# Rescheduling the attention gate (gate matmuls on the PE and their tanh on ACT) to a different stage of the first software pipeline

A Trainium2 kernel in raw Bass, reviewed for correctness before it was run.

## The reference

~~~python
import numpy as np
import jax
import jax.numpy as jnp
def _softmax(x, axis=-1):
    return jax.nn.softmax(x, axis=axis)
def _gelu(x):
    return jax.nn.gelu(x, approximate=True)
def _silu(x):
    return jax.nn.silu(x)
def _sigmoid(x):
    return jax.nn.sigmoid(x)
def _layernorm(x, axis=-1, eps=1e-05):
    m = jnp.mean(x, axis=axis, keepdims=True)
    v = jnp.var(x, axis=axis, keepdims=True)
    return (x - m) / jnp.sqrt(v + eps)
def _scatter_add(tgt, idx, src, axis=0):
    return tgt.at[idx].add(src)
def _segment_sum(src, seg, n):
    return jax.ops.segment_sum(src, seg, n)
kernel_name = 'mk_xattn_ffn_d1_seqx_r8_a43367'
def setup_inputs(seed: int=0):
    np.random.seed(seed)
    _w = jnp.asarray
    def _rec_inputs():
        import jax
        import jax.numpy as jnp
        _rk = jax.random.key(seed)
        x = 7.22e-05 + 1 * jax.random.normal(jax.random.fold_in(_rk, 1), (64, 128, 128), jnp.float32)
        _lenS = 128 - jax.random.randint(jax.random.fold_in(_rk, 7), (64,), 0, max(1, 128 // 4) + 1, jnp.int32)
        _lenS2 = 77 - jax.random.randint(jax.random.fold_in(_rk, 8), (64,), 0, max(1, 77 // 4) + 1, jnp.int32)
        _ctx_1024P = jax.random.normal(jax.random.fold_in(_rk, 11), (64, 16, 128), jnp.float32)
        _ctx_1024c = jax.random.dirichlet(jax.random.fold_in(_rk, 511), 0.3 * jnp.ones((16,), jnp.float32), (64, 77))
        _ctx_1024t = jnp.einsum('bsk,bkd->bsd', _ctx_1024c, _ctx_1024P)
        _ctx_1024t = _ctx_1024t * jax.lax.rsqrt(jnp.mean(jnp.square(_ctx_1024t)) + 1e-12) * 0.953939
        ctx_1024 = 0.00191187 + 0.999416 * (_ctx_1024t + 0.3 * jax.random.normal(jax.random.fold_in(_rk, 611), (64, 77, 128), jnp.float32))
        return (x, ctx_1024)
    x, ctx_1024 = _rec_inputs()
    def _L0_xattn_setup():
        import jax, jax.numpy as jnp
        import numpy as np
        EPS = 1e-06
        def _rmsnorm(x, w, eps=EPS):
            x32 = x.astype(jnp.float32)
            var = jnp.mean(x32 * x32, axis=-1, keepdims=True)
            return (x32 * jax.lax.rsqrt(var + eps)).astype(x.dtype) * w
        key = jax.random.key(seed)
        ks = jax.random.split(key, 6)
        B, S, K, H = (4, 256, 64, 128)
        return {'hidden_states': jax.random.normal(ks[0], (B, S, H), jnp.float32), 'memory_state': jax.random.normal(ks[1], (B, K, H), jnp.float32), 'q_w': jax.random.normal(ks[2], (H, H), jnp.float32) * (1.0 / np.sqrt(H)), 'k_w': jax.random.normal(ks[3], (H, H), jnp.float32) * (1.0 / np.sqrt(H)), 'norm_w': jnp.ones((H,), jnp.float32), 'gate_w': jax.random.normal(ks[4], (H, H), jnp.float32) * 0.02, 'gate_b': jnp.zeros((H,), jnp.float32)}
    _L0_xattn_all = _L0_xattn_setup()
    _L0_xattn_in = {k: v for k, v in _L0_xattn_all.items() if k in ('q_w', 'k_w', 'norm_w', 'gate_w', 'gate_b')}
    del _L0_xattn_all
    def _L0_ffn_setup():
        import jax, jax.numpy as jnp
        import numpy as np
        D = 128
        E = 8
        H = 256
        TOP_K = 2
        ALPHA = 0.5
        LN_EPS = 1e-05
        def _experts_all(x, W1, b1, W2, b2):
            h = jax.nn.relu(jnp.einsum('bld,edh->eblh', x, W1) + b1[:, None, None, :])
            return jnp.einsum('eblh,ehd->ebld', h, W2) + b2[:, None, None, :]
        def _selected_expert(x, expert_idx, W1, b1, W2, b2):
            oh = jax.nn.one_hot(expert_idx, E, dtype=x.dtype)
            return jnp.einsum('ebld,ble->bld', _experts_all(x, W1, b1, W2, b2), oh)
        def _layer_norm(x, gamma, beta):
            mu = jnp.mean(x, axis=-1, keepdims=True)
            var = jnp.mean(jnp.square(x - mu), axis=-1, keepdims=True)
            return (x - mu) * jax.lax.rsqrt(var + LN_EPS) * gamma + beta
        key = jax.random.key(seed)
        ks = jax.random.split(key, 8)
        x = jax.random.normal(ks[0], (2, 256, D), dtype=jnp.float32)
        gate_W = jax.random.normal(ks[1], (D, E), dtype=jnp.float32) * 0.02
        gate_b = jnp.zeros((E,), dtype=jnp.float32)
        W1 = jax.random.normal(ks[2], (E, D, H), dtype=jnp.float32) * 0.02
        b1 = jnp.zeros((E, H), dtype=jnp.float32)
        W2 = jax.random.normal(ks[3], (E, H, D), dtype=jnp.float32) * 0.02
        b2 = jnp.zeros((E, D), dtype=jnp.float32)
        ln_gamma = jnp.ones((D,), dtype=jnp.float32)
        ln_beta = jnp.zeros((D,), dtype=jnp.float32)
        return {'x': x, 'gate_W': gate_W, 'gate_b': gate_b, 'W1': W1, 'b1': b1, 'W2': W2, 'b2': b2, 'ln_gamma': ln_gamma, 'ln_beta': ln_beta}
    _L0_ffn_all = _L0_ffn_setup()
    _L0_ffn_in = {k: v for k, v in _L0_ffn_all.items() if k in ('gate_W', 'gate_b', 'W1', 'b1', 'W2', 'b2', 'ln_gamma', 'ln_beta')}
    del _L0_ffn_all
    return {'x': x, 'ctx_1024': ctx_1024, 'L0_xattn_q_w': _L0_xattn_in['q_w'], 'L0_xattn_k_w': _L0_xattn_in['k_w'], 'L0_xattn_norm_w': _L0_xattn_in['norm_w'], 'L0_xattn_gate_w': _L0_xattn_in['gate_w'], 'L0_xattn_gate_b': _L0_xattn_in['gate_b'], 'L0_ffn_gate_W': _L0_ffn_in['gate_W'], 'L0_ffn_gate_b': _L0_ffn_in['gate_b'], 'L0_ffn_W1': _L0_ffn_in['W1'], 'L0_ffn_b1': _L0_ffn_in['b1'], 'L0_ffn_W2': _L0_ffn_in['W2'], 'L0_ffn_b2': _L0_ffn_in['b2'], 'L0_ffn_ln_gamma': _L0_ffn_in['ln_gamma'], 'L0_ffn_ln_beta': _L0_ffn_in['ln_beta']}
def reference(x, ctx_1024, L0_xattn_q_w, L0_xattn_k_w, L0_xattn_norm_w, L0_xattn_gate_w, L0_xattn_gate_b, L0_ffn_gate_W, L0_ffn_gate_b, L0_ffn_W1, L0_ffn_b1, L0_ffn_W2, L0_ffn_b2, L0_ffn_ln_gamma, L0_ffn_ln_beta):
    import jax
    import jax.numpy as jnp
    def _L0_xattn_ref(hidden_states, memory_state, q_w, k_w, norm_w, gate_w, gate_b):
        import jax, jax.numpy as jnp
        import numpy as np
        EPS = 1e-06
        def _rmsnorm(x, w, eps=EPS):
            x32 = x.astype(jnp.float32)
            var = jnp.mean(x32 * x32, axis=-1, keepdims=True)
            return (x32 * jax.lax.rsqrt(var + eps)).astype(x.dtype) * w
        B, S, H = hidden_states.shape
        K = memory_state.shape[1]
        scale = 1.0 / np.sqrt(H)
        normed = _rmsnorm(hidden_states, norm_w)
        v_pool = jnp.concatenate([normed, memory_state], axis=1)
        q = jnp.einsum('bsh,oh->bso', normed, q_w)
        k = jnp.einsum('bth,oh->bto', v_pool, k_w)
        logits = jnp.einsum('bsd,btd->bst', q, k) * scale
        local = jnp.tril(jnp.ones((S, S), bool))
        mask = jnp.concatenate([local, jnp.ones((S, K), bool)], axis=1)
        logits = jnp.where(mask[None], logits, -jnp.inf)
        attn = jax.nn.softmax(logits, axis=-1)
        h_tilde = jnp.einsum('bst,bth->bsh', attn, v_pool)
        alpha = jax.nn.sigmoid(jnp.einsum('bsh,oh->bso', hidden_states, gate_w) + gate_b)
        return (1.0 - alpha) * hidden_states + alpha * h_tilde
    def _L0_ffn_ref(x, gate_W, gate_b, W1, b1, W2, b2, ln_gamma, ln_beta):
        import jax, jax.numpy as jnp
        import numpy as np
        D = 128
        E = 8
        H = 256
        TOP_K = 2
        ALPHA = 0.5
        LN_EPS = 1e-05
        def _experts_all(x, W1, b1, W2, b2):
            h = jax.nn.relu(jnp.einsum('bld,edh->eblh', x, W1) + b1[:, None, None, :])
            return jnp.einsum('eblh,ehd->ebld', h, W2) + b2[:, None, None, :]
        def _selected_expert(x, expert_idx, W1, b1, W2, b2):
            oh = jax.nn.one_hot(expert_idx, E, dtype=x.dtype)
            return jnp.einsum('ebld,ble->bld', _experts_all(x, W1, b1, W2, b2), oh)
        def _layer_norm(x, gamma, beta):
            mu = jnp.mean(x, axis=-1, keepdims=True)
            var = jnp.mean(jnp.square(x - mu), axis=-1, keepdims=True)
            return (x - mu) * jax.lax.rsqrt(var + LN_EPS) * gamma + beta
        residual = x
        gate_logits = jnp.einsum('bld,de->ble', x, gate_W) + gate_b
        gate_weights = jax.nn.softmax(gate_logits, axis=-1)
        topk_vals, topk_idx = jax.lax.top_k(gate_weights, TOP_K)
        boost = jax.lax.stop_gradient(x)
        outs = []
        for i in range(TOP_K):
            eo = _selected_expert(boost, topk_idx[:, :, i], W1, b1, W2, b2)
            outs.append(eo)
            if i < TOP_K - 1:
                boost = boost + ALPHA * jax.lax.stop_gradient(eo)
        fused = sum((topk_vals[:, :, i:i + 1] * outs[i] for i in range(TOP_K)))
        return _layer_norm(residual + fused, ln_gamma, ln_beta)
    x = x + _L0_xattn_ref(_layernorm(x, axis=-1), ctx_1024, L0_xattn_q_w, L0_xattn_k_w, L0_xattn_norm_w, L0_xattn_gate_w, L0_xattn_gate_b)
    x = x + _L0_ffn_ref(_layernorm(x, axis=-1), L0_ffn_gate_W, L0_ffn_gate_b, L0_ffn_W1, L0_ffn_b1, L0_ffn_W2, L0_ffn_b2, L0_ffn_ln_gamma, L0_ffn_ln_beta)
    return x
_drawn_inputs = setup_inputs
def setup_inputs(seed=0):
    import zlib
    import numpy as np
    out = dict(_drawn_inputs(seed))
    spreads = {'L0_xattn_norm_w': (1.0, 0.6),
     'L0_xattn_gate_b': (0.0, 0.477),
     'L0_ffn_gate_b': (0.0, 0.8),
     'L0_ffn_b1': (0.0, 0.8),
     'L0_ffn_b2': (0.0, 0.8),
     'L0_ffn_ln_gamma': (1.0, 0.2),
     'L0_ffn_ln_beta': (0.0, 0.1)}
    factors = {'L0_ffn_gate_W': 6.209, 'L0_ffn_W1': 8.0, 'L0_ffn_W2': 8.0}
    for name, (base, spread) in spreads.items():
        noise = np.random.default_rng([zlib.crc32(name.encode()), seed]).standard_normal(out[name].shape)
        drawn = base * np.exp(spread * noise) if base else spread * noise
        out[name] = jnp.asarray(drawn.astype(out[name].dtype))
    for name, factor in factors.items():
        out[name] = (out[name] * factor).astype(out[name].dtype)
    return out
~~~

## The kernel before

This version passed the check below.

Parts that the change does not touch are left out, as marked.

~~~python
from contextlib import ExitStack
import concourse.bass as bass
from concourse import mybir
F32 = mybir.dt.float32
BF16 = mybir.dt.bfloat16
U32 = mybir.dt.uint32
I32 = mybir.dt.int32
ALU = mybir.AluOpType
ACT = mybir.ActivationFunctionType
AX_X = mybir.AxisListType.X
B, S, D = 64, 128, 128
SC = 77
E, H = 8, 256
HH = H // 128
G = 2
NP = B // G
CODES = E * E
TILES = 120
T = S + SC
REC = 2 * D + 2
EPS_LN, EPS_RMS = 1e-5, 1e-6
NEG = -1.0e30
UNROLL = 4
TG = 2
UNITS = TILES // TG
BG = 4
PD = 4
RING = 8
ROWS = 4
SKIPPED = 1.0e6
WE = H + HH * D
# ... lines 32 to 46 left out
def program(nc, x, ctx, q_w, k_w, norm_w, gate_w, gate_b, router_w, router_b, W1, b1, W2, b2,
            gamma, beta, out):
    stack = ExitStack()
    with stack:
        def sb(name, shape, dt=F32):
            return stack.enter_context(nc.sbuf_tensor(name, shape, dt))
        def sem(name):
            return stack.enter_context(nc.semaphore(name))
        out_rows = out.rearrange("b s d -> (b s) d")
        records = nc.dram_tensor("records", [B * S, REC], F32).ap()
# ... lines 57 to 173 left out
        def bank(name):
            return stack.enter_context(nc.psum_tensor(name, [128, 512], F32))
# ... lines 176 to 228 left out
        SETUP_LOADS = 2 * G + 2
        parts = nc.dram_tensor("bias_parts", [3, 128 * 25], BF16).ap()
        BIAS = ((0, E * H // 128), (E * H // 128, E * D // 128), (24, 1))
# ... lines 232 to 248 left out
                sp.dma_start(rb_bc[:, g, :], row(router_b)).then_inc(s_w, 16)
                sp.dma_start(beta_bc[:, g, :], row(beta)).then_inc(s_w, 16)
            sp.dma_start(rw[:, :], router_w).then_inc(s_w, 16)
            sp.dma_start(gamma_bc[:, :], row(gamma)).then_inc(s_w, 16)
            sp.wait_ge(V_part, 1)
            for at, n in BIAS[::-1]:
                sp.dma_start(parts[:, 128 * at:128 * (at + n)].rearrange("t (p f) -> p t f", f=n),
                             part0[:, :, at:at + n], allow_slow_non_contiguous=n == 1).then_inc(s_bout, 16)
            sp.wait_ge(s_bout, 48)
            for (at, n), dst in zip(BIAS, (b1s[:, :, :].rearrange("t e h -> t (e h)"),
                                           b2s[:, :, :].rearrange("t e d -> t (e d)"), gbs[:, :])):
                sp.dma_start(dst, parts[:, 128 * at:128 * (at + n)]).then_inc(s_bin, 16)
            def body(i, k, live):
                if 0 in live and not (isinstance(i, int) and i < 2):
                    load(i, k)
                if isinstance(i, int) and i == 4:
                    for e in range(E):
                        sp.dma_start(We[:, e, 0:H], W1[e]).then_inc(s_we, 16)
                        sp.dma_start(We[:, e, H:WE].rearrange("p (s d) -> p s d", s=HH),
                                     W2[e].rearrange("(s p) d -> p s d", p=128)).then_inc(s_we, 16)
                if 7 in live:
                    q, r = i - 7, (k - 7) % 4
                    sp.wait_ge(h1_ready, q + 1)
                    sp.wait_ge(x1b_ready, q + 1)
                    sp.wait_ge(weights_ready, q + 1)
                    sp.dma_start(rec_v[q], rec[:, r, :, :]).then_inc(stored[r], 16)
            skewed(sp, NP, UNROLL, [0, 7], body)
            for r in range(4):
                sp.wait_ge(stored[r], 16 * (NP // 4))
        @block.gpsimd
        def _(pool):
            pool.memset(ident[:, :], 0.0)
            pool.memset(ident_h[:, :], 0.0)
            pool.memset(mask_h[:, :], 0.0)
            pool.memset(before_h[:, :], 0.0)
            pool.memset(rest_h[:, :], 0.0)
            pool.memset(ones_h[:, :], 1.0)
            pool.memset(zeros_h[:, :], 0.0)
            pool.memset(minus_half[:, :], -0.5)
            pool.iota(codes_i[:, :], [[1, 128]], base=0, channel_multiplier=0).then_inc(s_c, 1)
            pool.wait_ge(s_c, 1)
            for m in (ident, ident_h):
                pool.affine_select(out=m[:, :], in_=m[:, :], compare_op=ALU.not_equal, fill=1.0, base=0,
                                   pattern=[[-1, 128]], channel_multiplier=1)
            pool.affine_select(out=mask_h[:, :], in_=mask_h[:, :], compare_op=ALU.is_ge, fill=NEG, base=0,
                               pattern=[[-1, 128]], channel_multiplier=1)
            pool.affine_select(out=before_h[:, :], in_=before_h[:, :], compare_op=ALU.is_ge, fill=1.0, base=0,
                               pattern=[[-1, 128]], channel_multiplier=1)
            pool.affine_select(out=rest_h[:, :], in_=rest_h[:, :], compare_op=ALU.is_gt, fill=1.0, base=0,
                               pattern=[[1, 128]], channel_multiplier=-1)
            pool.tensor_copy(codes_f[:, :], codes_i[:, :]).then_inc(s_c, 1)
            pool.iota(token_i[:, :], [[S, B]], base=1, channel_multiplier=1)
            pool.iota(part_i[:, :], [[0, 1]], base=0, channel_multiplier=1)
            pool.memset(plan[:, :, :, :], 0)
            pool.memset(ones_f[:, :], 1.0).then_inc(s_c, 1)
            def body(i, k, live):
                if 1 in live:
                    q, r, b = i - 1, (k - 1) % 4, (k - 1) % 2
                    if isinstance(q, int) and q == 0:
                        pool.wait_ge(s_norm_w, 16 * G)
                    pool.wait_ge(tokens_normed, q + 1)
                    pool.tensor_tensor(vw[:, r, :, :], normed[:, b, :, :], w_bc[:, :, :], ALU.mult).then_inc(vw_ready, 1)
                if 0 in live:
                    q, b = i, k % 2
                    pool.wait_ge(var_ready, q + 1)
                    pool.tensor_tensor(scale[:, b].rearrange("p a g -> p (a g)"),
                                       var_ab[:, b].rearrange("p a g -> p (a g)"),
                                       minus_half[:, :], ALU.pow).then_inc(scales_ready, 1)
                if 3 in live:
                    q, r, b = i - 3, (k - 3) % 4, (k - 3) % 2
                    pool.wait_ge(gated_ready, q + 1)
                    pool.tensor_tensor(x1[:, b, :, :], gated[:, b, :, :], xh[:, r, :, :], ALU.add).then_inc(x1_ready, 1)
                    if isinstance(q, int) and q == 0:
                        pool.wait_ge(s_w, 16 * SETUP_LOADS)
                    pool.wait_ge(x1_ready, q + 1)
                    if not (isinstance(q, int) and q < 4):
                        pool.wait_ge(stored[r], (q - r) * 4)
                    pool.tensor_tensor(rec[:, r, :, D:2 * D], x1[:, b, :, :], beta_bc[:, :, :], ALU.add).then_inc(x1b_ready, 1)
                    pool.wait_ge(var1_ready, q + 1)
                    pool.tensor_tensor(scale1[:, b, :], var1[:, b, :], minus_half[:, 0:G], ALU.pow).then_inc(scale1_ready, 1)
            skewed(pool, NP, UNROLL, [0, 1, 3], body)
            pool.wait_ge(B_idx, 1)
            for r in range(4):
                pool.wait_ge(stored[r], 16 * (NP // 4))
            def unit(i, k, live):
                if 6 in live:
                    u, b = i - 6, k % 2
                    pool.wait_ge(varz_ready, u + 1)
                    pool.tensor_tensor(scalez[:, b, :], varz[:, b, :], minus_half[:, 0:TG], ALU.pow).then_inc(scalez_ready, 1)
                if 7 in live:
                    u, b = i - 7, (k - 7) % ROWS
                    pool.wait_ge(rows_ready, u + 1)
                    pool.nop(nofuse=True)
                    for g in range(TG):
                        n = (k - 7) % RING * TG + g
                        pool.indirect_dma_start(out_rows, bass.IndirectOffsetOnAxis(ap=scatter_now[:, n:n + 1], axis=0),
                                                row_out[:, b, g, :], None, bounds_check=B * S - 1, oob_is_err=False
                                                ).then_inc(scattered[b * TG + g], 16)
                if 1 in live:
                    u, r = i - 1, (k - 1) % RING
                    pool.wait_ge(gather_cols, u + 1)
                    free(pool, rows_ready, 1, u, RING)
                    pool.nop(nofuse=True)
                    for g in range(TG):
                        n = r * TG + g
                        pool.indirect_dma_start(tok[:, r, g, :], None, records,
                                                bass.IndirectOffsetOnAxis(ap=gather_now[:, n:n + 1], axis=0)
                                                ).then_inc(gathered[n], 16)
            skewed(pool, UNITS, RING, [1, 6, 7], unit)
            for n in range(ROWS * TG):
                pool.wait_ge(scattered[n], 16 * (UNITS // ROWS))
        @block.tensor
        def _(pe):
            pe.wait_ge(s_c, 2)
            pe.matmul(bR[:, 0:G * CODES], ones_h[:, :], zeros_h[:, :], start=True, stop=False, skip_group_check=True)
            pe.wait_ge(s_qkg, 48)
            pe.matmul(bL[:, 0:128], qw[:, :], kw[:, :], start=True, stop=True)
            pe.transpose(bL[:, 128:256], gw[:, :], ident[:, :]).then_inc(s_setup_pe, 1)
            def body(i, k, live):
                first = isinstance(i, int)
                if 1 in live:
                    q, r = i - 1, (k - 1) % 4
                    pe.wait_ge(x_ready[r], (q - r) * 8 + 32)
                    for g in range(G):
                        pe.transpose(bC[:, g * SC:(g + 1) * SC], c_in[:, r, g, :], ident[0:SC, 0:SC])
                    pe.wait_ge(tokens_normed, q + 1)
                    for g in range(G):
                        pe.transpose(bT[:, (G + g) * S:(G + g + 1) * S], h0_half[:, r, g, :], ident[:, :])
                    pe.wait_ge(vw_ready, q + 1)
                    for g in range(G):
                        mm = pe.transpose(bT[:, g * S:(g + 1) * S], vw[:, r, g, :], ident[:, :])
                    mm.then_inc(tokens_transposed, 1)
                if 4 in live:
                    q, r = i - 4, k % 4
                    pe.wait_ge(h1_ready, q + 1)
                    for g in range(G):
                        mm = pe.transpose(bH[:, g * S:(g + 1) * S], rec[:, r, g, 0:D], ident[:, :])
                    mm.then_inc(h1_transposed, 1)
                if 1 in live:
                    q, b = i - 1, (k - 1) % 2
                    if first and q == 0:
                        pe.wait_ge(s_setup_act, 1)
                    pe.wait_ge(tT_ready, q + 1)
                    pe.matmul(bC[:, G * SC:G * SC + G * S], score_m[:, :],
                              tT[:, b, 0, :, :].rearrange("p g s -> p (g s)"), start=True, stop=True).then_inc(scoremix_done, 1)
                    if first and q == 0:
                        pe.wait_ge(s_bin, 48)
                    for g in range(G):
                        pe.matmul(bZ[:, g * D:(g + 1) * D], tT[:, b, 1, g, :], gwT[:, :], start=True, stop=False)
                        mm = pe.matmul(bZ[:, g * D:(g + 1) * D], ones_h[0:3, :], gbs[:, :], start=False, stop=True)
                    mm.then_inc(gate_done, 1)
                if 2 in live:
                    q, b = i - 2, k % 2
                    pe.wait_ge(prob_ready, q + 1)
                    for g in range(G):
                        pe.transpose(bP[:, g * S:(g + 1) * S], prob[:, b, g, 0:S], ident[:, :])
                        mm = pe.transpose(bP[0:SC, (G + g) * S:(G + g + 1) * S], prob[:, b, g, S:T], ident[:, :])
                    mm.then_inc(prob_transposed, 1)
                if 1 in live:
                    q, b = i - 1, (k - 1) % 2
                    pe.wait_ge(cA_ready, q + 1)
                    for g in range(G):
                        A = cA[:, b, G * SC + g * S:G * SC + (g + 1) * S]
                        o = g * 256
                        pe.matmul(bL[:, o:o + S], A, tT[:, b, 0, g, :], start=True, stop=False)
                        pe.matmul(bL[:, o:o + S], ident_h[:, :], mask_h[:, :], start=False, stop=True)
                        mm = pe.matmul(bL[:, o + S:o + T], A, cA[:, b, g * SC:(g + 1) * SC], start=True, stop=True)
                    mm.then_inc(scores_done, 1)
                if 2 in live:
                    q, r, b = i - 2, (k - 2) % 4, k % 2
                    free(pe, diff_ready, 1, q, 1)
                    pe.wait_ge(pT_ready, q + 1)
                    for g in range(G):
                        pe.matmul(bO[:, g * D:(g + 1) * D], pTs[:, b, g, :], vw[:, r, g, :], start=True, stop=False)
                        mm = pe.matmul(bO[:, g * D:(g + 1) * D], pTc[:, b, g, :], c_in[:, r, g, :], start=False, stop=True)
                    mm.then_inc(attended, 1)
                if 6 in live:
                    q = i - 6
                    pe.wait_ge(hotR_ready, q + 1)
                    pair_hot = hot[:, bass.ts(q, G), :].rearrange("p g c -> p (g c)")
                    pe.matmul(bR[:, 0:G * CODES], rest_h[:, :], pair_hot, start=False, stop=False,
                              skip_group_check=True)
                    pe.matmul(bR[:, 0:CODES], ones_h[:, :], pair_hot[:, CODES:2 * CODES], start=False, stop=False,
                              skip_group_check=True).then_inc(rank_base_done, 1)
                if 5 in live:
                    q = i - 5
                    pe.wait_ge(hot_ready, q + 1)
                    pair_hot = hot[:, bass.ts(q, G), :].rearrange("p g c -> p (g c)")
                    pe.matmul(bR[:, 0:G * CODES], before_h[:, :], pair_hot, start=False,
                              stop=False, skip_group_check=True)
                    pe.matmul(bR[:, CODES:2 * CODES], ones_h[:, :], pair_hot[:, 0:CODES], start=False, stop=False,
                              skip_group_check=True).then_inc(rank_done, 1)
                if 4 in live:
                    q, b = i - 4, k % 2
                    pe.wait_ge(h1T_ready, q + 1)
                    for g in range(G):
                        mm = pe.matmul(bO[:, G * D + g * E:G * D + (g + 1) * E], h1T[:, b, g, :], rw[:, :],
                                       start=True, stop=True)
                    mm.then_inc(router_done, 1)
            skewed(pe, NP, UNROLL, [1, 2, 4, 5, 6], body)
            pe.wait_ge(diff_ready, NP)
            def group(i, k):
                pe.wait_ge(B_place, i + 1)
                pe.wait_ge(B_place_act, i + 1)
                for n in range(BG):
                    first, last = (isinstance(i, int) and i == at and n == at * (BG - 1) // (B // BG - 1)
                                   for at in (0, B // BG - 1))
                    mm = pe.matmul(bO[:, 0:TILES], is_place[:, k, n, :], is_tile[:, k, n, :], start=first, stop=last,
                                   skip_group_check=True)
                mm.then_inc(B_free, 1)
            for i in range(PD):
                group(i, i)
            with pe.Fori(1, B // BG // PD - 1) as turn:
                for k in range(PD):
                    group(turn * PD + k, k)
            for i in range(B // BG - PD, B // BG):
                group(i, i % PD)
            pe.wait_ge(B_col, 1)
            pe.matmul(bP[0:1, 0:128], tile_code[:, :], ident[:, :], start=True, stop=True).then_inc(B_row, 1)
            pe.wait_ge(s_we, 16 * 2 * E)
            pe.wait_ge(B_rowdone, 1)
            registers = [pe.alloc_register(f"pe_expert{n}") for n in range(4 * TG)]
            def up(dst, w, xt, e):
                for s in range(HH):
                    pe.matmul(dst[:, s * 128:(s + 1) * 128], w[:, s * 128:(s + 1) * 128], xt, start=True, stop=False)
                    mm = pe.matmul(dst[:, s * 128:(s + 1) * 128], b1s[:, bass.ds(e, 1), s * 128:(s + 1) * 128],
                                   ones_h[0:3, :], start=False, stop=True)
                return mm
            def down(dst, hT, e):
                for s in range(HH):
                    pe.matmul(dst, hT[:, s, :], We[:, bass.ds(e, 1), H + s * D:H + (s + 1) * D], start=s == 0, stop=False)
                return pe.matmul(dst, ones_h[0:3, :], b2s[:, bass.ds(e, 1), :], start=False, stop=True)
            def unit(i, k, live):
                pe.load(registers, plan[0:1, bass.ds(i, 1), :, :].rearrange("p u n g -> p (u n g)"))
                e = [pe.snap(r, min_val=0, max_val=E - 1) for r in registers]
                if 3 in live:
                    u, r = i - 3, (k - 3) % RING
                    for g in range(TG):
                        pe.wait_ge(gathered[r * TG + g], (u - r) * (16 // RING) + 16)
                        mm = pe.transpose(bT[:, g * 128:(g + 1) * 128], tok[:, r, g, 0:D], ident[:, :])
                    mm.then_inc(records_transposed, 1)
                if 4 in live:
                    u, b = i - 4, (k - 4) % 2
                    free(pe, mixed_ready, 1, u, 1)
                    pe.wait_ge(hid1_ready, u + 1)
                    for g in range(TG):
                        mm = down(bP[:, g * D:(g + 1) * D], hid1[:, b, g], e[2 * TG + g])
                    mm.then_inc(out1_done, 1)
                if 3 in live:
                    u, b = i - 3, (k - 3) % 2
                    pe.wait_ge(recordsT_ready, u + 1)
                    for g in range(TG):
                        mm = up(bC[:, g * H:(g + 1) * H], w_up1[:, b, g, :], h1t[:, b, g, :], e[g])
                    mm.then_inc(up1_done, 1)
                if 4 in live:
                    u, b = i - 4, (k - 4) % 2
                    pe.wait_ge(boost_ready, u + 1)
                    for g in range(TG):
                        mm = pe.transpose(bZ[:, g * 128:(g + 1) * 128], boost[:, b, g, :], ident[:, :])
                    mm.then_inc(boostT_done, 1)
                if 5 in live:
                    u, b = i - 5, (k - 5) % 2
                    free(pe, z_ready, TG, u, 1)
                    pe.wait_ge(hid2_ready, u + 1)
                    for g in range(TG):
                        mm = down(bR[:, g * D:(g + 1) * D], hid2[:, b, g], e[3 * TG + g])
                    mm.then_inc(out2_done, 1)
                if 4 in live:
                    u, b = i - 4, (k - 4) % 2
                    pe.wait_ge(boostT_ready, u + 1)
                    for g in range(TG):
                        mm = up(bO[:, g * H:(g + 1) * H], w_up2[:, b, g, :], boostt[:, b, g, :], e[TG + g])
                    mm.then_inc(up2_done, 1)
            skewed(pe, UNITS, RING, [3, 4, 5], unit)
        @block.scalar
        def _(act):
            for dst, src in ((qw, q_w), (kw, k_w), (gw, gate_w)):
                act.dma_start(dst[:, :], src).then_inc(s_qkg, 16)
            def body(i, k, live):
                if isinstance(i, int) and i == 1:
                    act.wait_ge(s_setup_pe, 1)
                    act.activation(score_m[:, :], bL[:, 0:128], ACT.Copy, scale=D ** -0.5)
                    act.activation(gwT[:, :], bL[:, 128:256], ACT.Copy).then_inc(s_setup_act, 1)
                if 4 in live:
                    q, r, b = i - 4, k % 4, k % 2
                    act.wait_ge(shift1_ready, q + 1)
                    for g in range(G):
                        a = act.activation(rec[:, r, g, 0:D], x1[:, b, g, :], ACT.Identity,
                                           bias=shift1[:, b, g:g + 1], scale=scale1[:, b, g:g + 1])
                    a.then_inc(h1_ready, 1)
                if 1 in live:
                    q, b = i - 1, (k - 1) % 2
                    act.wait_ge(tokens_transposed, q + 1)
                    act.activation(tT[:, b].rearrange("p a g s -> p (a g s)"), bT[:, :], ACT.Copy).then_inc(tT_ready, 1)
                if 2 in live:
                    q, b = i - 2, k % 2
                    act.wait_ge(max_ready, q + 1)
                    for g in range(G):
                        a = act.activation(prob[:, b, g, :], bL[:, g * 256:g * 256 + T], ACT.Exp,
                                           bias=negmax[:, b, g:g + 1], accum_out=denom[:, b, g:g + 1])
                    a.then_inc(prob_ready, 1)
                if 4 in live:
                    q, b = i - 4, k % 2
                    act.wait_ge(h1_transposed, q + 1)
                    act.activation(h1T[:, b].rearrange("p g s -> p (g s)"), bH[:, 0:G * S], ACT.Copy).then_inc(h1T_ready, 1)
                if 1 in live:
                    q, b = i - 1, (k - 1) % 2
                    act.wait_ge(scoremix_done, q + 1)
                    act.activation(cA[:, b, :], bC[:, 0:G * SC + G * S], ACT.Copy).then_inc(cA_ready, 1)
                if 2 in live:
                    q, b = i - 2, k % 2
                    act.wait_ge(prob_transposed, q + 1)
                    act.activation(pTs[:, b].rearrange("p g s -> p (g s)"), bP[:, 0:G * S], ACT.Copy, scale=0.5)
                    act.activation(pTc[:, b].rearrange("p g s -> p (g s)"), bP[0:SC, G * S:2 * G * S],
                                   ACT.Copy, scale=0.5).then_inc(pT_ready, 1)
                if 0 in live:
                    q, r, b = i, k, k % 2
                    act.wait_ge(shift_ready, q + 1)
                    for g in range(G):
                        for n, dst in enumerate((normed[:, b, g, :], h0_half[:, r, g, :])):
                            a = act.activation(dst, x_in[:, r, g, :], ACT.Identity,
                                               bias=shift[:, b, n, g:g + 1], scale=scale[:, b, n, g:g + 1])
                    a.then_inc(tokens_normed, 1)
                if 1 in live:
                    q, r = i - 1, (k - 1) % 4
                    act.wait_ge(gate_done, q + 1)
                    act.activation(tanh_z[:, r].rearrange("p g d -> p (g d)"), bZ[:, 0:G * D], ACT.Tanh).then_inc(tanh_ready, 1)
                if 5 in live:
                    q, b = i - 5, (k - 5) % 2
                    act.wait_ge(ldiff_ready, q + 1)
                    act.activation(lexp[:, b].rearrange("p g e -> p (g e)"), ldiff[:, b].rearrange("p g e -> p (g e)"),
                                   ACT.Exp).then_inc(lexp_ready, 1)
            skewed(act, NP, UNROLL, [0, 1, 2, 4, 5], body)
            act.wait_ge(B_rank, 1)
            def group(i, k):
                free(act, B_free, 1, i, PD)
                for n in range(BG - 1):
                    a = act.activation(distance[:, k, n, :], codes_f[:, :], ACT.Square, scale=-1.0,
                                       bias=place[:, bass.ds(i * BG + n, 1)])
                a.then_inc(B_distance, 1)
                act.wait_ge(B_distance, i + 1)
                act.activation(is_place[:, k, 0:BG - 1, :].rearrange("p n c -> p (n c)"),
                               distance[:, k].rearrange("p n c -> p (n c)"), ACT.Relu, scale=-1.0,
                               bias=ones_f[:, 0:1]).then_inc(B_place_act, 1)
            for i in range(PD):
                group(i, i)
            with act.Fori(1, B // BG // PD) as turn:
                for k in range(PD):
                    group(turn * PD + k, k)
            act.wait_ge(s_we, 16 * 2 * E)
            act.wait_ge(B_rowdone, 1)
            registers = [act.alloc_register(f"act_expert{n}") for n in range(2 * TG)]
            def weights(dst, e):
                return act.activation(dst, We[:, bass.ds(e, 1), 0:H], ACT.Copy)
            def unit(i, k, live):
                act.load(registers, plan[0:1, bass.ds(i + 1, 1), 0:2, :].rearrange("p u n g -> p (u n g)"))
                e = [act.snap(r, min_val=0, max_val=E - 1) for r in registers]
                if 3 in live:
                    u, b = i - 3, (k - 3) % 2
                    act.wait_ge(records_transposed, u + 1)
                    act.activation(h1t[:, b].rearrange("p g t -> p (g t)"), bT[:, 0:TG * 128], ACT.Copy).then_inc(recordsT_ready, 1)
                if 2 in live:
                    b = k % 2
                    for g in range(TG):
                        weights(w_up1[:, b, g, :], e[g])
                if 3 in live:
                    u, b = i - 3, (k - 3) % 2
                    act.wait_ge(up1_done, u + 1)
                    act.activation(hid1[:, b].rearrange("p g s t -> p (g s t)"), bC[:, :], ACT.Relu).then_inc(hid1_ready, 1)
                if 4 in live:
                    u, b = i - 4, (k - 4) % 2
                    act.wait_ge(boostT_done, u + 1)
                    act.activation(boostt[:, b].rearrange("p g t -> p (g t)"), bZ[:, 0:TG * 128], ACT.Copy).then_inc(boostT_ready, 1)
                if 3 in live:
                    b = (k - 3) % 2
                    for g in range(TG):
                        weights(w_up2[:, b, g, :], e[TG + g])
                if 4 in live:
                    u, b = i - 4, (k - 4) % 2
                    act.wait_ge(up2_done, u + 1)
                    act.activation(hid2[:, b].rearrange("p g s t -> p (g s t)"), bO[:, :], ACT.Relu).then_inc(hid2_ready, 1)
            skewed(act, UNITS, RING, [2, 3, 4], unit)
        @block.vector
        def _(dve):
            def body(i, k, live):
                if 2 in live:
                    q, b = i - 2, k % 2
                    dve.wait_ge(scores_done, q + 1)
                    dve.tensor_reduce(negmax[:, b, :], bL[:, :].rearrange("p (g t) -> p g t", g=G)[:, :, 0:T],
                                      AX_X, ALU.max, negate=True).then_inc(max_ready, 1)
                if 0 in live:
                    q, r = i, k
                    dve.wait_ge(x_ready[r], (q - r) * 8 + 32)
                    for g in range(G):
                        v = dve.bn_stats(stats[:, g, :], x_in[:, r, g, :])
                    v.then_inc(stats_ready, 1)
                if 4 in live:
                    q, b = i - 4, k % 2
                    dve.wait_ge(scale1_ready, q + 1)
                    dve.scalar_tensor_tensor(shift1[:, b, :], mv1[:, b, :, 0], -1.0, scale1[:, b, :],
                                             ALU.mult, ALU.mult).then_inc(shift1_ready, 1)
                if 1 in live:
                    q, r = i - 1, (k - 1) % 4
                    dve.wait_ge(tokens_normed, q + 1)
                    dve.scalar_tensor_tensor(xh[:, r, :, :], h0_half[:, r, :, :], 2.0, x_in[:, r, :, :],
                                             ALU.mult, ALU.add).then_inc(xh_ready, 1)
                if 5 in live:
                    q = i - 5
                    dve.wait_ge(router_done, q + 1)
                    dve.tensor_tensor(lg[:, :, :], bO[:, G * D:G * D + G * E].rearrange("p (g e) -> p g e", g=G),
                                      rb_bc[:, :, :], ALU.add).then_inc(lg_ready, 1)
                if 0 in live:
                    dve.wait_ge(stats_ready, i + 1)
                    if 3 not in live:
                        dve.nop(nofuse=True)
                if 3 in live:
                    q, b = i - 3, (k - 3) % 2
                    if 0 not in live:
                        dve.wait_ge(prob_ready, q + 1)
                    dve.reciprocal(rden[:, :], denom[:, b, :]).then_inc(rden_ready, 1)
                if 0 in live:
                    q, b = i, k % 2
                    for g in range(G):
                        v = dve.bn_aggr(mv[:, b, g, :], stats[:, g, :])
                    v.then_inc(mv_ready, 1)
                if 6 in live:
                    q = i - 6
                    dve.wait_ge(rank_done, q + 1)
                    dve.tensor_tensor(hotR[:, :, :], bR[:, 0:G * CODES].rearrange("p (g c) -> p g c", g=G),
                                      hot[:, bass.ts(q, G), :], ALU.mult).then_inc(hotR_ready, 1)
                if 0 in live:
                    q, b = i, k % 2
                    dve.wait_ge(mv_ready, q + 1)
                    dve.tensor_scalar(var_ab[:, b, 0, :], mv[:, b, :, 1], 1.0 + EPS_RMS, EPS_RMS * EPS_LN,
                                      ALU.mult, ALU.add)
                    dve.tensor_scalar(var_ab[:, b, 1, :], mv[:, b, :, 1], EPS_LN, 4.0, ALU.add, ALU.mult).then_inc(var_ready, 1)
                if 3 in live:
                    q, r, b = i - 3, (k - 3) % 4, (k - 3) % 2
                    dve.wait_ge(attended, q + 1)
                    dve.wait_ge(rden_ready, q + 1)
                    for g in range(G):
                        v = dve.scalar_tensor_tensor(diff[:, g, :], bO[:, g * D:(g + 1) * D], rden[:, g:g + 1],
                                                     h0_half[:, r, g, :], ALU.mult, ALU.subtract)
                    v.then_inc(diff_ready, 1)
                if 6 in live:
                    q, b = i - 6, k % 2
                    dve.wait_ge(hotR_ready, q + 1)
                    dve.tensor_reduce(rank[:, bass.ts(q, G)], hotR[:, :, :], AX_X, ALU.add).then_inc(rank_ready, 1)
                    dve.wait_ge(lexp_ready, q + 1)
                    dve.tensor_reduce(lsum[:, :], lexp[:, b, :, :], AX_X, ALU.add).then_inc(lsum_ready, 1)
                if 3 in live:
                    q, r, b = i - 3, (k - 3) % 4, (k - 3) % 2
                    dve.wait_ge(diff_ready, q + 1)
                    dve.scalar_tensor_tensor(gated[:, b, :, :], tanh_z[:, r, :, :], 1.0, diff[:, :, :],
                                             ALU.add, ALU.mult).then_inc(gated_ready, 1)
                if 5 in live:
                    q, b = i - 5, (k - 5) % 2
                    dve.wait_ge(lg_ready, q + 1)
                    dve.nop(nofuse=True)
                    for g in range(G):
                        v = dve.max(top[:, g, :], lg[:, g, :])
                    v.then_inc(top_ready, 1)
                if 6 in live:
                    q, r = i - 6, (k - 6) % 4
                    dve.wait_ge(lsum_ready, q + 1)
                    dve.reciprocal(rec[:, r, :, 2 * D:2 * D + 1], lsum[:, :].unsqueeze(2)).then_inc(weight1_ready, 1)
                if 5 in live:
                    q, b = i - 5, (k - 5) % 2
                    dve.wait_ge(top_ready, q + 1)
                    dve.tensor_tensor(ldiff[:, b, :, :], top[:, :, :], top[:, :, 0:1].to_broadcast([128, G, E]),
# ... lines 719 to 891 left out
_INS = ["x", "ctx_1024", "L0_xattn_q_w", "L0_xattn_k_w", "L0_xattn_norm_w", "L0_xattn_gate_w", "L0_xattn_gate_b",
        "L0_ffn_gate_W", "L0_ffn_gate_b", "L0_ffn_W1", "L0_ffn_b1", "L0_ffn_W2", "L0_ffn_b2", "L0_ffn_ln_gamma",
        "L0_ffn_ln_beta"]
_OUTS = [((B, S, D), "float32")]
def kernel(**inputs):
# ... lines 897 to 901 left out
    for name in _INS:
        a = np.ascontiguousarray(inputs[name])
        arrays[f"in_{name}_dram"] = a
        args.append(nc.dram_tensor(f"in_{name}_dram", a.shape, mybir.dt.from_np(a.dtype), kind="ExternalInput").ap())
    for n, (shape, dtype) in enumerate(_OUTS):
        args.append(nc.dram_tensor(f"out_{n}_dram", shape, mybir.dt.from_np(np.dtype(dtype)), kind="ExternalOutput").ap())
# ... lines 908 to 911 left out
~~~

## The change

The gate projection of a token pair and its tanh move from pipeline stage 1 to stage 2 on both engines that run them. The gate result is first needed by the blend in stage 3, so the stage-1 critical path (transposes, score mix, scores) loses work that can wait a trip. The buffers are already deep enough: `tT` holds two pairs, `tanh_z` holds four, and indices are rewritten to `i - 2` and `(k - 2) % 4`. No semaphore is added, and existing waits are meant to carry the ordering.

~~~diff
--- before.py
+++ after.py
@@ -390,8 +390,10 @@
                         pe.wait_ge(s_setup_act, 1)
                     pe.wait_ge(tT_ready, q + 1)
                     pe.matmul(bC[:, G * SC:G * SC + G * S], score_m[:, :],
                               tT[:, b, 0, :, :].rearrange("p g s -> p (g s)"), start=True, stop=True).then_inc(scoremix_done, 1)
+                if 2 in live:
+                    q, b = i - 2, k % 2
                     if first and q == 0:
                         pe.wait_ge(s_bin, 48)
                     for g in range(G):
                         pe.matmul(bZ[:, g * D:(g + 1) * D], tT[:, b, 1, g, :], gwT[:, :], start=True, stop=False)
@@ -568,10 +570,10 @@
                         for n, dst in enumerate((normed[:, b, g, :], h0_half[:, r, g, :])):
                             a = act.activation(dst, x_in[:, r, g, :], ACT.Identity,
                                                bias=shift[:, b, n, g:g + 1], scale=scale[:, b, n, g:g + 1])
                     a.then_inc(tokens_normed, 1)
-                if 1 in live:
-                    q, r = i - 1, (k - 1) % 4
+                if 2 in live:
+                    q, r = i - 2, (k - 2) % 4
                     act.wait_ge(gate_done, q + 1)
                     act.activation(tanh_z[:, r].rearrange("p g d -> p (g d)"), bZ[:, 0:G * D], ACT.Tanh).then_inc(tanh_ready, 1)
                 if 5 in live:
                     q, b = i - 5, (k - 5) % 2
~~~

## The check

The check is the build for the chip, then a run in the instruction-level simulator with its race detector on. The run must end, and the outputs must be finite and agree with the reference within bounds. The ways it can end:

A. it passes
B. a data race: two accesses to the same memory (SBUF, PSUM or DRAM) that nothing orders, a PSUM bank conflict among them
C. a semaphore race: a wait that different increments can meet, or an increment or clear that is not ordered with a wait and can change what the wait sees
D. deadlock or hang: instructions wait on each other for ever, whether the build finds the cycle, the simulator stops, or the run times out
E. NaN or inf turns up in an output or on the way
F. wrong values: finite, but they differ from the reference by more than the check allows
G. a read of memory that was never written or still holds another tile's data, or an access out of bounds
H. the build refuses the kernel: no space, an operand or instruction that the hardware rules do not allow, or a check of the builder such as low-precision accumulation
I. the chip stops the program with an error

## The review, before the run

Notation: pair p; trip i of an engine's `skewed` loop runs stage s on pair i − s. NP = 32.

**`tT[:, b, 1]`, written by ACT, read by the gate matmuls.** ACT writes pair p in trip p+1. The PE waited `tT_ready` ≥ p+1 in its own trip p+1, one trip before the gate now runs. `b = k % 2` equals (k−2) % 2, so the slot is right. Pair p+2 overwrites that slot after `act.wait_ge(tokens_transposed, q + 1)` reaches p+3. That increment comes in PE trip p+3, after the gate in PE trip p+2. Safe.

**`bZ`, PE write against the previous tanh read.** The gate of p+1 runs in PE trip p+3; the tanh of p runs in ACT trip p+2.
- While stage 1 is live, the PE has just waited `tT_ready` ≥ p+3, which comes from ACT trip p+3, after that tanh.
- In trip 33 stage 1 is dead. There `pe.wait_ge(h1_ready, q + 1)` with q = 29 needs ACT trip 33, which follows the tanh of pair 30 in ACT trip 32. Safe.

**Setup operands.** `gwT` is covered by `s_setup_act`, still waited in PE trip 1. `gbs` is covered by `s_bin` ≥ 48, now waited at i = 2, which is still an unrolled integer trip. Safe.

**Counts and deadlock.** `gate_done` gets one increment per pair. In trip i the PE produces pair i−2 and ACT waits for pair i−2. ACT's tanh needs only PE work from the same trip, and the ACT work that this PE work needs is all earlier. No cycle.

**`tanh_z[:, r]`, ACT write against DVE read.** This place deserves the least trust. The reader is `dve.scalar_tensor_tensor(gated[:, b, :, :], tanh_z[:, r, :, :], 1.0, diff[:, :, :],` in DVE trip p+3. The only wait in front of it is `dve.wait_ge(diff_ready, q + 1)`, DVE's own semaphore. `tanh_ready` is incremented, but no wait on it is shown on this path.

The old order was transitive: tanh of p in ACT trip p+1, then `pT_ready` in ACT trip p+2, then `attended` on the PE, then DVE's `attended` wait. Now the tanh sits in ACT trip p+2, after `pT_ready` and after `tokens_normed` of that trip. The Trainium skill's "Trainium Architecture — The Big Picture" says engines synchronize only through semaphores, so another chain is required.

DVE's waits in trip p+3 before the read:
- `scores_done` ≥ p+2, `attended` ≥ p+1, and where live `router_done` and `rank_done`, all come from PE trip p+2. Their ACT inputs (`tT`, `prob`, `cA`, `pT`, `h1T`) all precede the tanh in ACT's body.
- `tokens_normed` ≥ p+3 is attached to the ACT instruction just before the tanh.
- `scale1_ready` comes from Pool and depends on earlier gated pairs.
- `lexp_ready` ≥ p−2, in stage 6, comes from ACT trip p+2 after the tanh. This one does order the pair.

The `lexp_ready` wait exists only when stage 6 is live, from trip 6. Pairs 0, 1 and 2 are read in trips 3, 4 and 5 without it. For pair 0: tanh in ACT trip 2, read in DVE trip 3, strongest ACT edge `tokens_normed` ≥ 3, one instruction too early. The epilogue is covered: for pair 31, trip 34 waits `lexp_ready` ≥ 29.

In time, the tanh probably finishes first, because DVE still runs `xh`, `bn_aggr` and `diff` after `tokens_normed`. Values would then be right, but nothing orders the write and the read. The omitted DVE tail would have to wait on a late ACT semaphore in trips 2 to 4 to close this; stages 0 to 4 show no need for one.

**Reuse of `tanh_z`.** Four slots; pair p+4 is written three trips after the read and behind the DVE-dependent normalisation. Safe.

**Numerics, shapes, build.** Operands and arithmetic are unchanged.

Chances: A 12, B 80, C 1, D 2, E 1, F 2, G 1, H 1, I 0.

Forecast: B

## The result

The version failed with a data race.

~~~text
RaceCondition: Single-core race (core 0)
READ(tanh_z) without proper synchronization with prior op WRITE(tanh_z) which is Activation instruction #26, but this READ is only synchronized with Activation instructions through #25.
Prior Instruction I-5516 : ACT Activation wait:S[gate_done]>=1 out=[dt.float32@tanh_z_set:[[1024, 128], [1, 256]]] in=[dt.float32@bank4_set:[[512, 128], [1, 256]], 0, 1, 0] func=ActivationFunctionType.Tanh  update:S[tanh_ready]++1
Current Instruction I-7031 : DVE TensorScalarPtr wait:S[diff_ready]>=1 out=[dt.float32@gated_set:[[512, 128], [1, 256]]] in=[dt.float32@tanh_z_set:[[1024, 128], [1, 256]], 1, dt.float32@diff_set:[[256, 128], [1, 256]]] op0=AluOpType.add reverse0=False op1=AluOpType.mult reverse1=False apply_transpose=False is_tensor_scalar_addr=False is_scalar_tensor_tensor=True is_tensor_tensor_scan=False negate_second_output=False  update:S[gated_ready]++1
~~~

## The repair

A later version passed the same check. Against the failing version:

~~~diff
--- before.py
+++ after.py
@@ -694,18 +694,19 @@
                     v.then_inc(diff_ready, 1)
                 if 6 in live:
                     q, b = i - 6, k % 2
                     dve.wait_ge(hotR_ready, q + 1)
                     dve.tensor_reduce(rank[:, bass.ts(q, G)], hotR[:, :, :], AX_X, ALU.add).then_inc(rank_ready, 1)
                     dve.wait_ge(lexp_ready, q + 1)
                     dve.tensor_reduce(lsum[:, :], lexp[:, b, :, :], AX_X, ALU.add).then_inc(lsum_ready, 1)
                 if 3 in live:
                     q, r, b = i - 3, (k - 3) % 4, (k - 3) % 2
+                    dve.wait_ge(tanh_ready, q + 1)
                     dve.wait_ge(diff_ready, q + 1)
                     dve.scalar_tensor_tensor(gated[:, b, :, :], tanh_z[:, r, :, :], 1.0, diff[:, :, :],
                                              ALU.add, ALU.mult).then_inc(gated_ready, 1)
                 if 5 in live:
                     q, b = i - 5, (k - 5) % 2
                     dve.wait_ge(lg_ready, q + 1)
                     dve.nop(nofuse=True)
                     for g in range(G):
                         v = dve.max(top[:, g, :], lg[:, g, :])
~~~

## Why

**The fault.** The change moves the tanh one trip later on ACT and leaves its reader on DVE in place. The transitive chain that had ordered the read held for the old position and does not reach the new one.

The reader is in DVE stage 3. Its last wait is `dve.wait_ge(diff_ready, q + 1)`, a semaphore that DVE raises itself. The writer raises its own semaphore, `.then_inc(tanh_ready, 1)`, but no printed line of the failing version waits on it.

**Before the change.** The tanh of pair p ran in ACT trip p+1. In ACT trip p+2, later in the same queue, ACT raised `pT_ready`. The PE waited for it (`pe.wait_ge(pT_ready, q + 1)`) and raised `attended`. DVE then waited `dve.wait_ge(attended, q + 1)` in trip p+3. That chain put the tanh before the read without naming it.

**After the change.** The tanh of pair p runs in ACT trip p+2. In the body it comes after the `pT_ready` block and after the stage 0 block that raises `tokens_normed`. The `attended` chain now leaves ACT too early.

The message fits pair 0. Its prior instruction waits `S[gate_done]>=1`, which is q = 0 and so ACT trip 2. Its current instruction waits `S[diff_ready]>=1`, which is q = 0 and so DVE trip 3.

In DVE trip 3 the strongest shown edge from ACT is the stage 1 wait `dve.wait_ge(tokens_normed, q + 1)` with q = 2. It is met by the last normalising activation of ACT trip 2, which stands directly before the tanh.

Counting ACT's instructions:
- three `act.dma_start` lines;
- four activations in trip 0;
- eight in trip 1, the two setup copies among them;
- in trip 2, one `tT` copy, two Exp, one `cA` copy, two `pT` copies and four normalising activations.

That makes 25, and the tanh is the 26th. This matches "Activation instruction #26" and "through #25", provided the tool numbers from one and counts the DMA starts.

**Which pairs are exposed.** From trip 6, DVE passes `dve.wait_ge(lexp_ready, q + 1)` before the read. That semaphore is raised after the tanh in the ACT trip concerned. By the lines shown, pairs 0, 1 and 2 lack an order and later pairs have one by accident. The run reports one conflict, on pair 0, so pairs 1 and 2 rest on reading.

**The repair.** The single added line is `dve.wait_ge(tanh_ready, q + 1)`, in front of the read. ACT raises `tanh_ready` once per pair, on the tanh itself, so the value q+1 means that pair q's tanh has completed. This is a real dependency on the write, so it orders this read after its write in every trip. It adds no cycle: the tanh of ACT trip p+2 needs DVE results from trips up to p+2, and DVE waits for it in trip p+3. Nothing else changes, and that version passed.

The moved gate matmuls were not at fault. The repair leaves them and `bZ` untouched.

**Not settled.** The run does not show whether `tanh_z` held right or wrong values at the read. It also does not show whether moving the tanh ahead of the normalising activations would pass (not run).

## On a chip

It could do harm. The Trainium skill's "Trainium Architecture — The Big Picture" says engines run in parallel and synchronize only through semaphores, so DVE could read `tanh_z` before ACT has written it and blend in whatever that slot held. By the code, the exposed reads are the first uses of three of the four slots; how often the timing would lose is shown nowhere, and DVE's work between `tokens_normed` and the read may usually hide it.

## The review in hindsight

The review chose the right letter and the right pair of accesses. The deciding step was to list the cross-engine DVE waits before the read and place their ACT origins against the tanh's new position. That led to "For pair 0: tanh in ACT trip 2, read in DVE trip 3, strongest ACT edge `tokens_normed` ≥ 3, one instruction too early." The tool states the same gap as #26 against #25.

It also did not stop at `lexp_ready`. That wait orders the steady state, and checking when stage 6 becomes live showed that the first three reads, in trips 3 to 5, run without it.

Its clearance of `bZ`, `tT` and the semaphore counts agrees with the repaired version passing while those lines stayed the same. One step was left open: the omitted DVE tail could have held a closing wait. The review said so and judged it unlikely, and the run bears that out.

## What to carry to other kernels

When an instruction moves to a later pipeline stage, list its consumers and check that each waits on the producer's own semaphore, at the count of that write. Where the order is borrowed instead, check that it comes from an engine instruction behind the new position whose increment fires on completion, or from a drain there, not from a nop or semaphore increment with no covering wait or drain in front of it. An increment that no wait names is a sign that the order is borrowed from another chain, and a move can break that chain. Check the first trips apart from the steady state, because a wait in a later stage may order the loop only once that stage is live.
